# A change to a kernel

A Trainium2 kernel in raw Bass. Each change is traced through the code before it is run; then its result is given, and at the end why.

## The inputs

From the reference program:

~~~python
kernel_name = 'mk_pixart_seq_d4_seqx_r4_77e580'
~~~

The reference program's inputs, by name, type and shape:

~~~text
x: float32 [4, 1024, 256]
cond_1024: float32 [4, 256]
ctx_1024: float32 [4, 77, 256]
mask_BxS2_ik0: int32 [4, 77]
L0_xcond_ln_gamma: float32 [256]
L0_xcond_ln_beta: float32 [256]
L0_xcond_Wq: float32 [256, 256]
L0_xcond_Wk: float32 [256, 256]
L0_xcond_Wv: float32 [256, 256]
L0_xcond_router_W: float32 [768, 3]
L0_xcond_router_b: float32 [3]
L0_xcond_e_w1: float32 [3, 768, 512]
L0_xcond_e_b1: float32 [3, 512]
L0_xcond_e_w2: float32 [3, 512, 256]
L0_xcond_e_b2: float32 [3, 256]
L0_xcond_gate_w1: float32 [768, 256]
L0_xcond_gate_b1: float32 [256]
L0_xcond_gate_w2: float32 [256, 256]
L0_xcond_gate_b2: float32 [256]
L0_xcond_out_w: float32 [256, 256]
L0_xcond_out_b: float32 [256]
L1_xcond_ln1_g: float32 [256]
L1_xcond_ln1_b: float32 [256]
L1_xcond_ln3_g: float32 [256]
L1_xcond_ln3_b: float32 [256]
L1_xcond_ln2_g: float32 [256]
L1_xcond_ln2_b: float32 [256]
L1_xcond_sa_wq: float32 [256, 256]
L1_xcond_sa_bq: float32 [256]
L1_xcond_sa_wk: float32 [256, 256]
L1_xcond_sa_bk: float32 [256]
L1_xcond_sa_wv: float32 [256, 256]
L1_xcond_sa_bv: float32 [256]
L1_xcond_sa_wo: float32 [256, 256]
L1_xcond_sa_bo: float32 [256]
L1_xcond_ca_wq: float32 [256, 256]
L1_xcond_ca_bq: float32 [256]
L1_xcond_ca_wk: float32 [256, 256]
L1_xcond_ca_bk: float32 [256]
L1_xcond_ca_wv: float32 [256, 256]
L1_xcond_ca_bv: float32 [256]
L1_xcond_ca_wo: float32 [256, 256]
L1_xcond_ca_bo: float32 [256]
L1_xcond_tp_w: float32 [256, 768]
L1_xcond_tp_b: float32 [768]
L1_xcond_w1: float32 [256, 1024]
L1_xcond_b1: float32 [1024]
L1_xcond_w2: float32 [1024, 256]
L1_xcond_b2: float32 [256]
L2_xcond_adaln_w: float32 [256, 1536]
L2_xcond_adaln_b: float32 [1536]
L2_xcond_qkv_w: float32 [256, 768]
L2_xcond_qkv_b: float32 [768]
L2_xcond_sa_proj_w: float32 [256, 256]
L2_xcond_sa_proj_b: float32 [256]
L2_xcond_q_w: float32 [256, 256]
L2_xcond_q_b: float32 [256]
L2_xcond_kv_w: float32 [256, 512]
L2_xcond_kv_b: float32 [512]
L2_xcond_ca_proj_w: float32 [256, 256]
L2_xcond_ca_proj_b: float32 [256]
L2_xcond_fc1_w: float32 [256, 1024]
L2_xcond_fc1_b: float32 [1024]
L2_xcond_fc2_w: float32 [1024, 256]
L2_xcond_fc2_b: float32 [256]
L3_xcond_Wq: float32 [256, 256]
L3_xcond_bq: float32 [256]
L3_xcond_Wkv: float32 [256, 512]
L3_xcond_bkv: float32 [512]
L3_xcond_Wp: float32 [256, 256]
L3_xcond_bp: float32 [256]
L3_xcond_Wss_q: float32 [256, 512]
L3_xcond_bss_q: float32 [512]
L3_xcond_Wss_kv: float32 [256, 512]
L3_xcond_bss_kv: float32 [512]
~~~

## The kernel

This version passes the check below. Parts that the changes do not touch are left out, as marked.

~~~python
from contextlib import ExitStack
import concourse.bass as bass
from concourse import mybir
F32 = mybir.dt.float32
F32R = mybir.dt.float32r
I32 = mybir.dt.int32
ACT = mybir.ActivationFunctionType
ALU = mybir.AluOpType
AX = mybir.AxisListType
P = 128
B, N, D, S = 4, 1024, 256, 77
KC = D // P
NT = N // P
HALF = 512
NH = N // HALF
TPH = HALF // P
HEADS, HD = 16, 16
GH = 4
GROUPS = HEADS // GH
SP_ = S + 1
E, RH = 3, 512
SW = SP_ + E
RM = E * RH // P
GM = D // P
# ... lines 25 to 33 stand in the diff
SCALE = HD ** -0.5
COLS = [("L0_ln_gamma", 2), ("L0_ln_beta", 2), ("L0_e_b1", RM), ("L0_gate_b1", GM),
        ("L1_ln1_g", 2), ("L1_ln1_b", 2), ("L1_ln3_g", 2), ("L1_ln3_b", 2), ("L1_ln2_g", 2), ("L1_ln2_b", 2),
# ... lines 37 to 39 left out
COL, NCOL = {}, 0
# ... lines 41 to 47 left out
class Marks:
    def __init__(self, known=None):
        self.known, self.count, self.at, self.bank = known, {}, {}, {}
        self.start, self.now = {}, None
    def add(self, sem, step=None, by=1):
        self.count[sem.name] = self.count.get(sem.name, 0) + by
        if step is not None:
            assert (sem.name, self.now, step) not in self.at, step
            self.at[sem.name, self.now, step] = self.count[sem.name]
        return by
# ... lines 58 to 64 left out
    def upto(self, loop, it, sem, steps):
        if self.known is None:
            return it + 1
        k = self.known
        if not steps:
            return k.start[loop, it, sem.name]
        return max(k.at[sem.name, (loop, it) if (sem.name, (loop, it), step) in k.at else None, step] for step in steps)
    def put(self, step, bank):
        self.bank[self.now, step] = bank
    def where(self, step):
        return 0 if self.known is None else self.known.bank[self.now, step]
MODULES = [("L1sa", "self"), ("L1ca", "cross"), ("L1mlp", "mlp"), ("L2sa", "self"), ("L2ca", "cross"), ("L2mlp", "mlp"),
           ("L3ca", "cross")]
KIND = dict(MODULES)
def pass_schedule():
# ... lines 80 to 84 left out
    def self_lead(tag):
        first = tag == "L1sa"
        put(tag, ("T", 0), *[("load",)] * first, ("P", "q", 0, 0), ("P", "k", 0, 0), ("N", 1), ("T", 1),
# ... lines 88 to 93 stand in the diff
                    maxima += [("A", g, n, t, j) for i in range(2) for t in range(TPH) for j in (i, 2 + i)]
                    maxima += [("both", g, n, TPH - 1)]
                    last = [("M", g, n)]
                    continue
# ... lines 98 to 112 stand in the diff
            while taken < len(maxima) and (maxima[taken][0] != "A" or sum(m[0] == "A" for m in maxima[:taken]) < upto):
                put(tag, maxima[taken])
# ... lines 115 to 121 left out
        end = len(units)
# ... lines 123 to 158 left out
    def cross_lead(tag, before):
        first, then = projections("q", 0)
# ... lines 161 to 185 left out
        last = maxima[24:] + [("M", 0, 1)]
# ... lines 187 to 210 left out
    def mlp(tag, follow):
# ... lines 212 to 219 left out
    for i, (tag, kind) in enumerate(MODULES):
        follow = MODULES[i + 1][0] if i + 1 < len(MODULES) else None
        before = MODULES[i - 1][0] if i and MODULES[i - 1][1] == "self" else None
# ... lines 223 to 231 left out
PASS = pass_schedule()
# ... lines 233 to 237 left out
def stacked(e, lo, hi):
    return slice(STACK * e + lo, STACK * e + hi)
# ... lines 240 to 242 left out
def stacks_for(tag, engine, g, n, j):
    cross = KIND[tag] == "cross"
    pairs, halves = ((2 * g, 2 * g + 1), (0,)) if cross else ((2 * g + j // 2,), (j % 2,))
    return [(tag,) + stack for k in PASS if k[:2] == (tag, "K") for _, pair, stack, by in stack_pairs(*k[2:])
            if by == engine and pair in pairs and (k[5] in halves if k[3] == "k" else k[5] == n)]
def constant_rows(row):
    import numpy as np
# ... lines 250 to 261 stand in the diff
                    for row in places[part]:
                        for d in range(HD):
                            out[(2 * pp + e) * HD + d, SEL[which] + part * (PAIRS // KC) + pp, STACK * e + row + d] = 1.0
    return out
def build(nc, T, M):
    ctx = ExitStack()
    with ctx:
        at = [16512]
        def place(name, shape, dt=F32, offset=None):
            size = 4
            for d in shape[1:]:
                size *= d
            size = -(-size // 32) * 32
            if offset is None:
                offset = at[0]
                at[0] += size
            return nc.alloc_sbuf_tensor_at(name, shape, dt, offset=offset)
        def sem(name):
            return ctx.enter_context(nc.semaphore(name))
        r1 = at[0]
        qs = place("qs", [P, PAIRS, N], F32R)
        ks = place("ks", [P, PAIRS, N], F32R)
        kz = place("kz", [P, PAIRS, 2, SP_], F32R, offset=at[0] - 4 * PAIRS * N)
        behind = at[0] - 4 * PAIRS * N + 4 * PAIRS * 2 * SP_ + 4 * 32
        W1h = place("W1h", [P, KC, FF], F32R, offset=behind)
        W2h = place("W2h", [P, FM, D], F32R, offset=behind + 4 * KC * FF)
        hTl = place("hTl", [P, KC, N], F32R, offset=behind + 4 * KC * FF + 4 * FM * D)
        assert behind + 4 * KC * FF + 4 * FM * D + 4 * KC * N <= at[0]
        hidh = place("hidh", [P, NH, FM, HALF], F32R, offset=r1)
        r1_end, at[0] = at[0], r1
# ... lines 292 to 302 left out
        at[0] = r1_end
        r2 = at[0]
        probs = place("probs", [P, 4, GH, HALF])
        r2_end, at[0] = at[0], r2
        qh = place("qh", [P, KC, N], F32R)
        ql = place("ql", [P, KC, N], F32R)
# ... lines 309 to 314 stand in the diff
        at[0] = r2
        hidh0 = place("hidh0", [P, 2, 4, HALF], F32R)
        hidl0 = place("hidl0", [P, 2, 4, HALF], F32R)
        assert at[0] <= r2_end
        at[0] = r2
# ... lines 320 to 325 left out
        at[0] = r2_end
# ... lines 327 to 336 left out
        whole = place("whole", [P, 4, HALF], offset=at[0] - 4 * NT * D)
# ... lines 338 to 344 left out
        wT = place("wT", [P, N], offset=at[0] - 4 * N)
        sg = place("sg", [P, 2, 2, D])
        mrow = place("mrow", [P, N], offset=at[0] - 4 * N)
# ... lines 348 to 353 stand in the diff
        sskv = place("sskv", [P, KC, 2 * D], offset=at[0] - 4 * (RM * P + D + E + 5))
        W2ol = place("W2ol", [P, RM, D], F32R)
        kv0T = place("kv0T", [P, 2 * KC, SP_])
# ... lines 357 to 361 left out
        at[0] = after_slots
        xin = place("xin", [P, NT, D])
        ident = place("ident", [P, P])
        sel = place("sel", [P, NSEL + 1, P], F32R)
        cols = place("cols", [P, NCOL])
# ... lines 367 to 387 left out
        row = [rows_now[:, i * D:(i + 1) * D] for i in range(6)]
        grow, rrow = row[0], row[1]
        st = small[:, 0:6 * NT].rearrange("p (t k) -> p t k", k=6)
        mv = small[:, 48:48 + 2 * NT].rearrange("p (t k) -> p t k", k=2)
# ... lines 392 to 397 stand in the diff
        rmx, rs, rrs = place("rmx", [P, NT]), place("rs", [P, NT]), place("rrs", [P, NT])
        mods = place("mods", [P, 16])
# ... lines 400 to 404 left out
        ps = ctx.enter_context(nc.psum_tensor("ps", [P, 8, HALF], F32))
# ... lines 406 to 409 left out
        W1 = slot[2][:].rearrange("p (c n) -> p c n", c=KC)
        W2 = slot[3][:].rearrange("p (c n) -> p c n", c=FM)
        mm_done, act_done, dve_done, pool_done = sem("mm_done"), sem("act_done"), sem("dve_done"), sem("pool_done")
        constants_loaded = sem("constants_loaded")
        experts_loaded = {name: sem(f"experts_{name}_loaded") for name in ("kv", "q", "fold", "tokens", "in", "out")}
        xin_loaded, residual_loaded, conditions_loaded = sem("xin_loaded"), sem("residual_loaded"), sem("conditions_loaded")
        slot_loaded = [sem(f"slot{i}_loaded") for i in range(4)]
# ... lines 417 to 422 stand in the diff
        block = ctx.enter_context(nc.Block())
        def col(name, c):
            return cols[:, COL[name] + c:COL[name] + c + 1]
        ATT = {
# ... lines 427 to 437 left out
        SLOT_OF.update(L1mlp=slot_loaded[2], L2mlp=slot_loaded[2])
# ... lines 439 to 448 left out
        ROWS_AT = {"sa_bo": 0, "ca_bo": 1, "b2": 2, "g_sa": 3, "sa_proj_b": 4, "g_ff": 5, "fc2_b": 6}
        OUTPUT_OF = {"sa_bo": (("L1_sa_bv", 0), 0), "sa_proj_b": (("L2_qkv_b", 4), 1)}
        LOADED = 16
# ... lines 452 to 457 stand in the diff
        def whole_of(name):
            same_half = [k for k in PASS if k[:2] == name[:2] and k[4] == name[4]]
            i = same_half.index(name)
            return 2 * name[4] + i % 2, same_half[i - 2] if i >= 2 else None
# ... lines 462 to 464 left out
        def _(sp):
            sp.dma_start(ident[:], T["ident"]).then_inc(constants_loaded, LOADED)
            sp.dma_start(router[:], wide(T["router_W"])).then_inc(constants_loaded, LOADED)
            sp.dma_start(cols[:], T["cols"]).then_inc(constants_loaded, LOADED)
            sp.dma_start(rows[:], T["rows"]).then_inc(constants_loaded, LOADED)
            sp.dma_start(eb2T[:], wide(T["e_b2T"])).then_inc(constants_loaded, LOADED)
            sp.dma_start(sel_in[:], T["sel"]).then_inc(constants_loaded, LOADED)
# ... lines 472 to 492 left out
            sp.wait_ge(mm_done, M.upto("blocks", 0, mm_done, ()))
            sp.wait_ge(pool_done, M.upto("blocks", 0, pool_done, ()))
            for k, n in enumerate(("wq", "wk", "wv", "wo")):
                sp.dma_start(w256(0, k), wide(T[f"L1_sa_{n}"])).then_inc(slot_loaded[0], M.add(slot_loaded[0], ("L1sa", k), LOADED))
            for it in M.passes("blocks"):
                def upto(sem, *steps):
                    return M.upto("blocks", it, sem, steps)
# ... lines 500 to 502 left out
                sp.wait_ge(pool_done, upto(pool_done))
                sp.dma_start(rows_now[:, 0:5 * D], T["rows_of"][it][:, 0:5 * D].to_broadcast([P, 5 * D])
                             ).then_inc(rows_loaded, M.add(rows_loaded, None, LOADED))
                r = ROW["ca_proj_b"]
                sp.dma_start(row[5][:], T["rows"][r:r + 1, :].to_broadcast([P, D])).then_inc(rows_loaded, M.add(rows_loaded, "first", LOADED))
# ... lines 508 to 515 stand in the diff
                        sp.wait_ge(act_done, upto(act_done, (tag,) + step))
                        for e in range(2):
                            sp.dma_start(qs[stacked(e, MAXROW, MAXROW + 1), 0:w // 2, n * HALF:(n + 1) * HALF].bitcast(F32),
                                         mrow[e:w:2, z * HALF:(z + 1) * HALF]
                                         ).then_inc(maxima_stacked[0][n], M.add(maxima_stacked[0][n], (tag, e), LOADED))
                def send_maxima(tag, g, n, t):
                    z, landed = maxima_of(tag, g, n)[0], maxima_stacked[g][n]
                    sp.wait_ge(dve_done, upto(dve_done, (tag, "both", g, n, t)))
                    at_column = n * HALF + t * P
                    for j in range(GH):
# ... lines 526 to 533 stand in the diff
                        elif kind == "M":
                            z, landed = maxima_of(tag, g, n)[0], maxima_stacked[g][n]
                            sp.wait_ge(act_done, upto(act_done, (tag, "M", g, n)))
                            for j in range(GH):
                                sp.dma_start(qs[stacked(j % 2, MAXROW, MAXROW + 1), 2 * g + j // 2, half].bitcast(F32),
                                             mrow[TPH * j:TPH * (j + 1), z * HALF:z * HALF + P]
                                             ).then_inc(landed, M.add(landed, (tag, j - GH + 2), LOADED))
                        elif kind == "O" and g < GROUPS - 1:
                            sp.wait_ge(act_done, upto(act_done, (tag, "O", g, n)))
# ... lines 543 to 547 left out
                            if (g, n) == (0, 0):
                                sp.wait_ge(pool_done, upto(pool_done, *[k for k in PASS if k[:2] == (tag, "P")]))
# ... lines 550 to 556 left out
                        elif kind == "W":
                            sp.wait_ge(weights_stored[n], upto(weights_stored[n], (tag, g)))
                            if g == 2:
                                sp.wait_ge(pool_done, upto(pool_done, (tag, "Q", 1, n)))
# ... lines 561 to 565 left out
                sp.wait_ge(pool_done, upto(pool_done, ("row", "L1sa")))
                sp.dma_start(xin[:], T["x0"][it + 1].rearrange("(t p) d -> p t d", p=P)).then_inc(x_loaded, M.add(x_loaded, None, LOADED))
                sp.wait_ge(mm_done, upto(mm_done, ("L1sa", "o", 3)))
                sp.dma_start(w256(0, 0, 768), wide(T["L2_qkv_w"])).then_inc(slot_loaded[0], M.add(slot_loaded[0], ("L2sa", 0), LOADED))
                sp.dma_start(w256(0, 3), wide(T["L2_sa_proj_w"])).then_inc(slot_loaded[0], M.add(slot_loaded[0], ("L2sa", 3), LOADED))
                stack_maxima("L1ca")
                sp.wait_ge(mm_done, upto(mm_done, ("L1ca", "o", 3)))
# ... lines 573 to 582 stand in the diff
                             ).then_inc(rows_loaded, M.add(rows_loaded, None, LOADED))
                sp.dma_start(row[2][:], T["rows"][r:r + 1, :].to_broadcast([P, D])).then_inc(rows_loaded, M.add(rows_loaded, "second", LOADED))
                send_outputs("L2sa")
                sp.wait_ge(mm_done, upto(mm_done, ("L2sa", "o", 3)))
                for k, n in enumerate(("wq", "wk", "wv", "wo")):
                    sp.dma_start(w256(0, k), wide(T[f"L1_sa_{n}"])).then_inc(slot_loaded[0], M.add(slot_loaded[0], None, LOADED))
                stack_maxima("L2ca")
                sp.wait_ge(mm_done, upto(mm_done, ("L2mlp", "up", NH - 1, FM - 1)))
                sp.dma_start(w256(2, 0), wide(T["L3_Wq"])).then_inc(slot_loaded[2], M.add(slot_loaded[2], ("L3ca", 0), LOADED))
                sp.dma_start(w256(2, 1, 512), wide(T["L3_Wkv"])).then_inc(slot_loaded[2], M.add(slot_loaded[2], ("L3ca", 1), LOADED))
                sp.dma_start(w256(2, 3), wide(T["L3_Wp"])).then_inc(slot_loaded[2], M.add(slot_loaded[2], ("L3ca", 3), LOADED))
                stack_maxima("L3ca")
        @block.tensor
        def _(pe):
            owner = {}
            ring = [0]
            def mm(out, lhsT, rhs, start=True, stop=True):
                return pe.matmul(out, lhsT, rhs, start=start, stop=stop)
# ... lines 601 to 697 left out
                def upto(sem, *steps):
                    return M.upto("experts", it, sem, steps)
# ... lines 700 to 804 left out
            for it in M.passes("blocks"):
# ... lines 806 to 809 left out
                def upto(sem, *steps):
                    return M.upto("blocks", it, sem, steps)
                weights_used, entered, scored = set(), set(), set()
                for name in PASS:
# ... lines 814 to 816 left out
                    if tag in ATT:
                        _, wq, wk, wv, wo, *_ = ATT[tag]
                        src = {"L3ca": kvT}.get(tag, ctxT if cross else hT)
# ... lines 820 to 851 left out
                        rings["single"] += 1
                        return (2 + rings["single"] % 4,)
# ... lines 854 to 860 stand in the diff
                        for c in range(KC):
                            b, banks = small()
                            _, act_was, dve_was = take((ln, "T", n, c), act=(ln, "hT", n, c), banks=banks)
# ... lines 864 to 870 left out
                    if kind == "cT":
                        b, banks = small()
                        _, act_was, dve_was = take(name, act="kvT", banks=banks)
# ... lines 874 to 877 left out
                    elif kind == "P":
                        which, c, n = step[1:]
                        w, rows_in, kn = (wq, hT, HALF) if which == "q" else (wk, src, SP_ if cross else HALF)
# ... lines 881 to 886 left out
                    elif kind == "V":
# ... lines 888 to 891 left out
                        for i in range(1 if cross else 2):
                            t = 2 * t2 + i
                            for k in range(KC):
# ... lines 895 to 901 stand in the diff
                        stacks = stack_pairs(who, which, c, n)
                        pe.wait_ge(pool_done, upto(pool_done, (tag, "P", which, c, n)))
# ... lines 904 to 906 left out
                        for pp, pair, stack, by in stacks:
                            b, act_was, dve_was = take((tag,) + stack, banks=single(), **{by: (tag,) + stack})
                            banks.append(b)
# ... lines 910 to 921 stand in the diff
                        g, n, t, j = step[1:]
                        a, banks = small()
                        _, act_was, dve_was = take(name, dve=name, banks=banks)
                        pe.wait_ge(act_done, upto(act_done, *stacks_for(tag, "act", g, n, j), *act_was))
                        pe.wait_ge(dve_done, upto(dve_done, *stacks_for(tag, "dve", g, n, j), *dve_was))
                        tt = slice((TPH * n + t) * P, (TPH * n + t + 1) * P)
                        if cross:
                            for pair in (2 * g, 2 * g + 1):
# ... lines 930 to 938 stand in the diff
                        z, w, _, _ = maxima_of(tag, g, n)
                        a, banks = small()
                        _, act_was, dve_was = take(name, act=name, banks=banks)
                        pe.wait_ge(act_done, upto(act_done, *act_was))
                        last = (tag, "A", GROUPS - 1, n, TPH - 1, 0) if cross else (tag, "both", g, n, TPH - 1)
                        pe.wait_ge(dve_done, upto(dve_done, last, *dve_was))
# ... lines 945 to 949 left out
                    elif kind == "S":
# ... lines 951 to 953 left out
                        if cross:
                            b = 2 + 2 * (rings["wide"] % 2)
                            rings["wide"] += 1
                            _, act_was, dve_was = take(name, act=name, banks=(b, b + 1))
# ... lines 958 to 962 left out
                        half = slice(n * HALF, (n + 1) * HALF)
                        if cross:
                            for e in range(2):
# ... lines 966 to 972 stand in the diff
                        full = (tag, "PV", g, n, kt)
                        u = buffer_of(full)
# ... lines 975 to 980 left out
                        elif kt == 0 and (kind == "PVh" or not halved):
                            out = (tag, "O", g, n)
                            _, act_was, dve_was = take(full, banks=(7,), **{"dve" if by_dve(*out) else "act": out})
                            pe.wait_ge(dve_done, upto(dve_done, *dve_was))
                        pe.wait_ge(act_done, upto(act_done, (tag, "S", g, n, kt, GH - (2 if cross else 1)), (tag, "V", 0 if cross else kt // 2), *act_was))
# ... lines 986 to 990 left out
                    elif kind == "OT":
                        g, n = step[1:]
                        a, banks = small()
                        _, act_was, dve_was = take(name, dve=(tag, "tok", g, n), banks=banks)
# ... lines 995 to 1000 left out
                    elif kind == "aT":
                        n, c = step[1:]
                        a, banks = small()
                        _, act_was, dve_was = take(name, banks=banks, **{"dve" if by_dve(*name) else "act": name})
# ... lines 1005 to 1020 left out
                    elif kind == "o":
                        t2 = step[1]
                        a, banks = small()
                        _, act_was, dve_was = take(name, dve=(tag, "x", t2), banks=banks)
# ... lines 1025 to 1047 left out
        def _(act):
# ... lines 1049 to 1112 left out
                def upto(sem, *steps):
                    return M.upto("experts", it, sem, steps)
# ... lines 1115 to 1171 left out
            GELU = {"L1mlp": (ACT.Gelu, "L1_b1"), "L2mlp": (ACT.Gelu_apprx_tanh, "L2_fc1_b")}
            for it in M.passes("blocks"):
                def upto(sem, *steps):
                    return M.upto("blocks", it, sem, steps)
                for name in PASS:
# ... lines 1177 to 1179 left out
                    if tag in ATT:
                        bq, bk, bv = ATT[tag][5:]
                    if kind == "load":
                        load_conditions(it, "blocks")
                        act.dma_start(mi[:], T["mask"][it]).then_inc(conditions_loaded, M.add(conditions_loaded, None, LOADED))
# ... lines 1185 to 1193 left out
                    elif kind == "cT":
# ... lines 1195 to 1197 left out
                        for c in range(KC):
                            act.activation(kvT[:, c, 0:S], ps[:, b, c * S:(c + 1) * S], ACT.Identity, bias=mod3[:, 6 + c:7 + c],
                                           scale=mod3[:, 4 + c:5 + c]).then_inc(act_done, M.add(act_done, ("kvT", c)))
                            act.activation(kvT[:, c, S:SP_], ps[:, b, (c + 1) * S - 1:(c + 1) * S], ACT.Identity, bias=mod3[:, 6 + c:7 + c],
# ... lines 1202 to 1211 stand in the diff
                                       bias=col(bias[0], bias[1] + c)).then_inc(act_done, M.add(act_done, name))
                    elif kind == "V":
                        t2, i = step[1], 1 if cross else 2
                        src = ps[0:kw, M.where(name), 0:i * D].rearrange("p (i h d) -> p i h d", i=i, d=HD)
                        act.wait_ge(mm_done, upto(mm_done, name))
                        act.activation(v[0:kw, 2 * t2:2 * t2 + i, :, 0:2 * HD:2], src, ACT.Copy).then_inc(act_done, M.add(act_done, name))
                    elif kind == "K":
                        which, n = step[2], step[4]
                        for _, pair, stack, by in stack_pairs(*step[1:]):
# ... lines 1221 to 1226 left out
                            elif cross:
                                if tag != "L3ca":
                                    act.wait_ge(dve_done, upto(dve_done, (tag, "zero")))
# ... lines 1230 to 1235 left out
                    elif kind == "M":
                        g, n = step[1:]
                        z, w, _, _ = maxima_of(tag, g, n)
                        act.wait_ge(mm_done, upto(mm_done, name))
                        k, m = (w, HALF) if cross else (TPH * GH, P)
                        act.activation(mrow[0:k, z * HALF:z * HALF + m], ps[0:k, M.where(name), 0:m], ACT.Copy
                                       ).then_inc(act_done, M.add(act_done, name))
# ... lines 1243 to 1248 stand in the diff
                        else:
                            src, dst = ps[:, M.where(name), :], probs[:, u % 4, j, :]
# ... lines 1251 to 1257 left out
                    elif kind == "O" and not cross and not by_dve(*name):
                        g, n = step[1:]
                        act.wait_ge(mm_done, upto(mm_done, (tag, "PV", g, n, NT - 1)))
                        if g:
                            act.wait_ge(outputs_moved[n], upto(outputs_moved[n], (tag, g - 1)))
                            act.wait_ge(sums_moved[n], upto(sums_moved[n], (tag, g - 1, GH - 1)))
# ... lines 1264 to 1272 left out
                    elif kind == "up":
                        n, m = step[1:]
                        func, bias = GELU[tag]
# ... lines 1276 to 1288 left out
        def _(dve):
            def stats(upto, tag, t, src):
                dve.bn_stats(st[:, t, :], src[:, t, :]).then_inc(dve_done, M.add(dve_done, (tag, "st", t)))
# ... lines 1292 to 1299 left out
            def normalise(upto, tag, h, src):
                dve.wait_ge(pool_done, upto(pool_done, (tag, "rstd", h)))
                for t in range(TPH * h, TPH * h + TPH):
                    dve.tensor_scalar(tok[:, t, :], src[:, t, :], mv[:, t, 0:1], rstd[:, t:t + 1], ALU.subtract, ALU.mult
# ... lines 1304 to 1309 stand in the diff
            dve.wait_ge(dve_done, 1)
            def before(sem, *steps):
# ... lines 1312 to 1317 left out
            for i in range(RM // 2):
                dve.wait_ge(act_done, before(act_done, ("W2oh", i)))
                part = slice(2 * i, 2 * i + 2)
                dve.tensor_tensor(W2ol[:, part, :], ps[:, M.where(("W2o", i)), :].rearrange("p (i d) -> p i d", i=2), W2oh[:, part, :].bitcast(F32),
                                  ALU.subtract).then_inc(dve_done, M.add(dve_done, ("W2ol", i)))
# ... lines 1323 to 1334 left out
            for i, parts in enumerate(MODULATED):
                dve.wait_ge(mm_done, before(mm_done, ("modulated", i)))
                b = M.where(("modulated", i))
                for j, (w, n, names) in enumerate(parts):
                    src, at_row = ps[0:B, b, j * D:(j + 1) * D], ROWS_AT[names[-1]]
# ... lines 1340 to 1359 left out
                def upto(sem, *steps):
                    return M.upto("experts", it, sem, steps)
# ... lines 1362 to 1465 left out
                def upto(sem, *steps):
                    return M.upto("blocks", it, sem, steps)
# ... lines 1468 to 1590 left out
        def _(pool):
# ... lines 1592 to 1609 left out
                def upto(sem, *steps):
                    return M.upto("experts", it, sem, steps)
# ... lines 1612 to 1622 left out
            for it in M.passes("blocks"):
                def upto(sem, *steps):
                    return M.upto("blocks", it, sem, steps)
                for name in PASS:
# ... lines 1627 to 1643 left out
                        pool.tensor_tensor(x[:], xin[:] if tag == "L1sa" else x[:], row[ROW_OF[tag]][:].unsqueeze(1).to_broadcast([P, NT, D]), ALU.add
                                           ).then_inc(pool_done, M.add(pool_done, ("row", tag)))
                    elif kind == "Q":
# ... lines 1647 to 1650 left out
                        both = hT[r, g // 2, n * HALF:(n + 1) * HALF]
                        pool.tensor_tensor(both, both, weights(n, r), ALU.mult).then_inc(pool_done, M.add(pool_done, name))
                    elif kind == "T" and KIND[tag] == "mlp":
                        split_tokens(upto, ln, hTl, step[1])
                    elif kind == "up":
                        n, m = step[1:]
                        pool.wait_ge(act_done, upto(act_done, name))
                        pool.tensor_tensor(hidl[:, n, m, :], hid[:, n, m, :], hidh[:, n, m, :].bitcast(F32), ALU.subtract
                                           ).then_inc(pool_done, M.add(pool_done, name))
                    elif kind == "split":
                        w, hi, lo, loaded = (W1, W1h, W1l, slot_loaded[2]) if step[1] == "W1" else (W2, W2h, W2l, slot_loaded[3])
                        pool.wait_ge(loaded, upto(loaded, tag))
                        if step[1] == "W1":
                            before = MODULES[[m for m, _ in MODULES].index(tag) - 2][0]
                            pool.wait_ge(mm_done, upto(mm_done, (before, "S", GROUPS - 1, NH - 1, NT - 1, GH - 1)))
                        pool.tensor_tensor(hi[:], w, zero.unsqueeze(2).to_broadcast(w.shape), ALU.add).then_inc(pool_done, M.add(pool_done, name + ("hi",)))
                        pool.wait_ge(pool_done, upto(pool_done, name + ("hi",)))
# ... lines 1668 to 1677 stand in the diff
    import numpy as np
    import concourse.bacc as bacc
    from concourse.bass_utils import run_bass_kernel_spmd
    def given(name):
        for full in (name, name.replace("_", "_xcond_", 1)):
            if full in inputs:
                return np.asarray(inputs[full])
        raise KeyError(name)
# ... lines 1686 to 1692 stand in the diff
    rows = np.stack([given("L0_out_b"), given("L0_gate_b2"), given("L1_sa_bo"), tp_b[0], tp_b[1], tp_b[2], given("L1_ca_bo"),
                     given("L1_b2"), given("L2_sa_proj_b"), ada[2], ada[5], given("L2_ca_proj_b"), given("L2_fc2_b"),
                     given("L3_bp"), router_b])
    ctx, cond, mask = given("ctx_1024"), given("cond_1024"), given("mask_BxS2_ik0")
    twice = np.concatenate([ctx, ctx[:, S - 1:S]], axis=1)
    arrays = {
# ... lines 1699 to 1703 left out
    for n in ("L0_Wk", "L0_Wv", "L0_e_w1", "L0_gate_w1", "L0_gate_w2", "L0_out_w", "L1_sa_wq", "L1_sa_wk", "L1_sa_wv",
              "L1_sa_wo", "L1_ca_wq", "L1_ca_wk", "L1_ca_wv", "L1_ca_wo", "L1_tp_w", "L1_w1", "L1_w2", "L2_adaln_w", "L2_qkv_w",
# ... lines 1706 to 1711 stand in the diff
        T = {n: nc.dram_tensor(f"in_{n}", a.shape, mybir.dt.from_np(a.dtype), kind="ExternalInput").ap() for n, a in arrays.items()}
        T["x0"] = nc.dram_tensor("x_after_block0", (B + 1, N, D), F32, kind="Internal").ap()
# ... lines 1714 to 1724 left out
~~~

## The check

Each version is built for the chip and then run in the instruction-level simulator with its race detector on. The run must end, and the outputs must be finite and agree with the reference within bounds. A version can fail by a data race, a semaphore race, a deadlock, NaN or inf, wrong values, a read of memory that it has not written, or a refusal by the build. The simulator fills memory that was never written with NaN and refuses most reads of bytes that still belong to an earlier tile. The race detector takes semaphore waits and drains, with what follows from them, as order. Queue order serves between TensorE's matmuls and transposes, except in the row-tile case below; on another engine it does not order a compute instruction's write after an earlier compute instruction's read, whatever the distance. It also counts as data races, when nothing orders them, two engines on one PSUM bank and 32-partition quadrant, reads included; two matmuls from different row tiles of one tiling mode into one bank and quadrant; and two Pool instructions in which different Q7 cores both read or both write the same 16 partitions, the cores being counted from each operand's start partition. A wait on an engine's compute instruction covers its earlier compute instructions. Most reads of SBUF or PSUM bytes last written under another tensor's name are refused, padding included.

## Change 1, to the kernel above

~~~diff
--- before.py
+++ after.py
@@ -25,9 +25,11 @@
 FF = 4 * D
 FM = FF // P
 STACK = 64
-MAXROW = 32
-MASKROW = 33
+MAXROW = 48
+MASKROW = 49
+PLACES = {"q": ((0, 16), (32,)), "k": ((0, 32), (16,))}
 PAIRS = HEADS // 2
+PROBS_KEPT = 2
 NSEL = 2 * 2 * (PAIRS // KC)
 SEL = {"q": 0, "k": NSEL // 2}
 MASKED = -1.0e30
@@ -88,6 +90,7 @@
             ("K", "dd--", "q", 0, 0), ("K", "aa--", "k", 0, 0), *[("mask",)] * first)
     def self_attention(tag, follow):
         maxima, last = [], []
+        moves = [("X", 2, which, e) for e in range(2) for which in "qk"]
         for g in range(GROUPS):
             for n in range(NH):
                 if (g, n) == (0, 0):
@@ -98,15 +101,15 @@
                 for t in range(TPH):
                     maxima += [("A", g, n, t, 0)] + last + [("A", g, n, t, j) for j in range(1, GH)]
                     last = [("both", g, n, t)]
+                    if g < 2:
+                        last += moves[:2]
+                        moves = moves[2:]
         maxima += last
-        def pair_of(which, c, n, first, who="a"):
-            return ("K", 2 * who + "--" if first else "--" + 2 * who, which, c, n)
-        beside = {2: [("P", "k", 0, 1)], 4: [("P", "q", 0, 1)], 6: [("V", 0), pair_of("k", 0, 1, True)],
-                  8: [pair_of("q", 0, 0, False)], 9: [pair_of("k", 0, 0, False)], 10: [("P", "q", 1, 0)], 11: [pair_of("k", 0, 1, False)],
-                  12: [("P", "k", 1, 0), pair_of("q", 0, 1, True)], 13: [pair_of("q", 0, 1, False)], 14: [("P", "q", 1, 1)],
-                  15: [pair_of("q", 1, 0, True, "A")], 16: [("P", "k", 1, 1)], 17: [pair_of("q", 1, 0, False, "A"), pair_of("k", 1, 0, True, "A")],
-                  18: [pair_of("k", 1, 0, False, "A"), pair_of("q", 1, 1, True, "A")],
-                  19: [pair_of("q", 1, 1, False, "A"), pair_of("k", 1, 1, True, "A")], 20: [pair_of("k", 1, 1, False, "A"), ("add",)]}
+        def pair_of(which, n):
+            return ("K", "aa--", which, 0, n)
+        beside = {2: [("P", "k", 0, 1)], 4: [("P", "q", 0, 1)], 6: [pair_of("k", 1)], 8: [pair_of("q", 1)],
+                  9: [("X", 1, which, e) for e in range(2) for which in "qk"] + [("V", 0)], 11: [("P", "q", 1, 0)], 13: [("P", "k", 1, 0)],
+                  15: [("P", "q", 1, 1)], 17: [("P", "k", 1, 1), ("add",)]}
         taken = 0
         def more(upto):
             nonlocal taken
@@ -250,12 +253,20 @@
     out = np.zeros((P, 1), np.float32)
     out[[row, STACK + row]] = 1.0
     return out
+def heads_apart(a, blocks):
+    import numpy as np
+    columns = np.arange(a.shape[-1])
+    for block in range(blocks):
+        for first, heads in ((P // 2, GH), (P, 2 * GH)):
+            at = block * D + first
+            columns[at:at + heads * HD] = at + np.arange(heads * HD).reshape(heads, HD).T.ravel()
+    return a[..., columns]
 def selections():
     import numpy as np
     out = np.zeros((P, NSEL + 1, P), np.float32)
     for pp in range(PAIRS // KC):
         out[2 * HD * pp, NSEL, [MASKROW, STACK + MASKROW]] = 1.0
-    for which, places in (("q", ((0, 16), (48,))), ("k", ((0, 48), (16,)))):
+    for which, places in PLACES.items():
         for part in range(2):
             for pp in range(PAIRS // KC):
                 for e in range(2):
@@ -309,6 +320,8 @@
         kh = place("kh", [P, KC, N], F32R)
         kl = place("kl", [P, KC, N], F32R)
         assert at[0] <= r2_end
+        kept = {(which, 0): [place(f"{which}0{part}", [P, N], F32R, offset=r2 + 4 * (PROBS_KEPT * GH * HALF + (2 * i + k) * N))
+                             for k, part in enumerate("hl")] for i, which in enumerate("qk")}
         at[0] = r2
         hidl = place("hidl", [P, NH, FM, HALF], F32R, offset=r2)
         hid = place("hid", [P, NH, FM, HALF])
@@ -348,6 +361,8 @@
         W1l = place("W1l", [P, KC, FF], F32R, offset=at[0] + 2 * 4 * 2048)
         W2l = place("W2l", [P, FM, D], F32R, offset=at[0] + 3 * 4 * 2048)
         hTl0 = place("hTl0", [P, KC, N], F32R, offset=at[0])
+        kept.update({(which, 1): [place(f"{which}1{part}", [P, N], F32R, offset=at[0] + 4 * (2 * 2048 + (2 * i + k) * N))
+                                  for k, part in enumerate("hl")] for i, which in enumerate("qk")})
         slot = [place(f"slot{i}", [P, 2048]) for i in range(4)]
         after_slots, at[0] = at[0], at[0] - 3 * 4 * 2048
         u0 = place("u0", [P, RM * P + D + E])
@@ -392,6 +407,7 @@
         ve, rstd, nhalf = small[:, 64:72], small[:, 72:80], small[:, 80:88]
         zero = small[:, 88:89]
         nmx, es, rc4 = small[:, 102:110], small[:, 110:118], small[:, 118:126]
+        ones = place("ones", [P, PAIRS // KC * N // P])
         lg = place("lg", [P, NT, E])
         qs_rows, ks_rows = (cols[:, COL[n]:COL[n] + 1] for n in ("qs_rows", "ks_rows"))
         rc = place("rc", [P, TPH * GH])
@@ -417,6 +433,7 @@
         modulation_loaded, conditions4_loaded, modulation_stored = sem("modulation_loaded"), sem("conditions4_loaded"), sem("modulation_stored")
         mods_loaded, rows_loaded, x_loaded = sem("mods_loaded"), sem("rows_loaded"), sem("x_loaded")
         maxima_stacked = [[sem(f"maxima_{g}_{n}_stacked") for n in range(NH)] for g in range(GROUPS)]
+        group_moved, heads_moved = sem("group_moved"), sem("heads_moved")
         outputs_moved, sums_moved = ([sem(f"{what}_{n}_moved") for n in range(NH)] for what in ("outputs", "sums"))
         weights_stored, weights_spread = ([sem(f"weights_{n}_{what}") for n in range(NH)] for what in ("stored", "spread"))
         x_stored, out_stored = sem("x_stored"), [sem(f"out{t2}_stored") for t2 in range(4)]
@@ -452,6 +469,14 @@
         def wide(src):
             return src.rearrange("(c p) n -> p c n", p=P)
         UNITS = {tag: [k for k in PASS if k[:2] == (tag, "PV")] for tag in ATT}
+        def parts_of(tag, which, c):
+            hi, lo = (qh, ql) if which == "q" else (kh, kl)
+            return kept[which, c] if KIND[tag] == "self" else (hi[:, c], lo[:, c])
+        def heads_of(tag, which, part, e):
+            c, first = (0, P // 2) if part == 1 else (1, 0)
+            dst, pairs = (qs, ks)[which == "k"], slice(PAIRS // KC // 2, PAIRS // KC) if part == 1 else slice(PAIRS // KC, PAIRS)
+            return [(dst[stacked(e, row, row + HD), pairs, :].bitcast(F32), tile[first + e:P:2, :].bitcast(F32))
+                    for tile, rows_at in zip(parts_of(tag, which, c), PLACES[which]) for row in rows_at]
         def buffer_of(name):
             tag, _, g, n, kt = name[:5]
             return UNITS[tag].index((tag, "PV", g, n, kt)) % 4
@@ -508,8 +533,6 @@
                 sp.dma_start(mods[:], T["mods_of"][it]).then_inc(mods_loaded, M.add(mods_loaded, "mods", LOADED))
                 for k, n in enumerate(("wq", "wk", "wv", "wo")):
                     sp.dma_start(w256(1, k), wide(T[f"L1_ca_{n}"])).then_inc(slot_loaded[1], M.add(slot_loaded[1], ("L1ca", k), LOADED))
-                sp.dma_start(W1, wide(T["L1_w1"])).then_inc(slot_loaded[2], M.add(slot_loaded[2], "L1mlp", LOADED))
-                sp.dma_start(W2, wide(T["L1_w2"])).then_inc(slot_loaded[3], M.add(slot_loaded[3], "L1mlp", LOADED))
                 def stack_maxima(tag):
                     for n in range(NH):
                         z, w, _, step = maxima_of(tag, 0, n)
@@ -526,8 +549,27 @@
                         sp.dma_start(qs[stacked(j % 2, MAXROW, MAXROW + 1), 2 * g + j // 2, at_column:at_column + P].bitcast(F32),
                                      mx[:, z, 0, TPH * j + t:TPH * j + t + 1]
                                      ).then_inc(landed, M.add(landed, (tag, j - GH + 2) if t == TPH - 1 else None, LOADED))
+                def send_heads(tag, part, which, e):
+                    moved, c = group_moved if part == 1 else heads_moved, part - 1
+                    end = (tag, part) if (which, e) == ("k", 1) else None
+                    for n in range(NH):
+                        sp.wait_ge(pool_done, upto(pool_done, (tag, "P", which, c, n)))
+                    if which == "k":
+                        pairs = slice(PAIRS // KC // 2, PAIRS // KC) if part == 1 else slice(PAIRS // KC, PAIRS)
+                        sp.dma_start(ks[stacked(e, MAXROW, MAXROW + 1), pairs, :].bitcast(F32), ones[0:(pairs.stop - pairs.start) * N // 32, :]
+                                     ).then_inc(moved, M.add(moved, None, LOADED))
+                    for i, (dst, src) in enumerate(heads_of(tag, which, part, e)):
+                        sp.dma_start(dst, src).then_inc(moved, M.add(moved, end if i == 2 else None, LOADED))
+                    if part == 2 and end:
+                        sp.wait_ge(heads_moved, upto(heads_moved, end))
+                        for dst, s, name in (W1, 2, {"L1sa": "L1_w1", "L2sa": "L2_fc1_w"}[tag]), (W2, 3, {"L1sa": "L1_w2", "L2sa": "L2_fc2_w"}[tag]):
+                            then = tag[:2] + "mlp"
+                            sp.dma_start(dst, wide(T[name])).then_inc(slot_loaded[s], M.add(slot_loaded[s], then, LOADED))
                 def send_outputs(tag):
-                    for _, kind, g, n, *rest in [k for k in PASS if k[0] == tag and k[1] in ("both", "M", "O", "R", "W")]:
+                    for _, kind, g, n, *rest in [k for k in PASS if k[0] == tag and k[1] in ("both", "M", "O", "R", "W", "X")]:
+                        if kind == "X":
+                            send_heads(tag, g, n, *rest)
+                            continue
                         half, rows_of = slice(n * HALF, (n + 1) * HALF), slice(g % 2 * (P // 2), (g % 2 + 1) * (P // 2))
                         if kind == "both" and (g, n) != (0, 0):
                             send_maxima(tag, g, n, rest[0])
@@ -573,10 +615,6 @@
                 sp.dma_start(w256(1, 0), wide(T["L2_q_w"])).then_inc(slot_loaded[1], M.add(slot_loaded[1], ("L2ca", 0), LOADED))
                 sp.dma_start(w256(1, 1, 512), wide(T["L2_kv_w"])).then_inc(slot_loaded[1], M.add(slot_loaded[1], ("L2ca", 1), LOADED))
                 sp.dma_start(w256(1, 3), wide(T["L2_ca_proj_w"])).then_inc(slot_loaded[1], M.add(slot_loaded[1], ("L2ca", 3), LOADED))
-                sp.wait_ge(mm_done, upto(mm_done, ("L1mlp", "up", NH - 1, FM - 1)))
-                sp.dma_start(W1, wide(T["L2_fc1_w"])).then_inc(slot_loaded[2], M.add(slot_loaded[2], "L2mlp", LOADED))
-                sp.wait_ge(mm_done, upto(mm_done, ("L1mlp", "o", 3)))
-                sp.dma_start(W2, wide(T["L2_fc2_w"])).then_inc(slot_loaded[3], M.add(slot_loaded[3], "L2mlp", LOADED))
                 sp.wait_ge(pool_done, upto(pool_done, ("row", "L1mlp")))
                 r = ROW["bp"]
                 sp.dma_start(rows_now[:, 0:2 * D], T["rows_of"][it][:, 5 * D:7 * D].to_broadcast([P, 2 * D])
@@ -854,7 +892,7 @@
                     if kind in ("P", "V") and tag not in weights_used:
                         weights_used.add(tag)
                         pe.wait_ge(SLOT_OF[tag], upto(SLOT_OF[tag], LAST_LOAD[tag]))
-                    if kind in ("begin", "load", "mask", "N", "add", "O", "R", "W", "Q", "both", "zero", "context", "out", "split"):
+                    if kind in ("begin", "load", "mask", "N", "add", "O", "R", "W", "Q", "both", "zero", "context", "out", "split", "X"):
                         continue
                     if kind == "T":
                         n = step[1]
@@ -895,7 +933,7 @@
                                 ins = mm(ps[0:kw, b, i * D:(i + 1) * D], src[:, k, t * P:t * P + kw], wv[:, k, :], k == 0, k == KC - 1)
                     elif kind == "K":
                         who, which, c, n = step[1:]
-                        hi, lo = (qh, ql) if which == "q" else (kh, kl)
+                        hi, lo = parts_of(tag, which, c)
                         kn = SP_ if cross and which == "k" else HALF
                         part = slice(n * HALF, n * HALF + kn)
                         masked = tag == "L1ca" and which == "k"
@@ -910,12 +948,12 @@
                             pe.wait_ge(act_done, upto(act_done, *act_was))
                             pe.wait_ge(dve_done, upto(dve_done, *dve_was))
                             r = slice(0, P) if who.isupper() else slice(2 * HD * pp, 2 * HD * (pp + 1))
-                            mm(ps[:, b, 0:kn], sel[r, SEL[which] + pp, :], hi[r, c, part], True, False)
+                            mm(ps[:, b, 0:kn], sel[r, SEL[which] + pp, :], hi[r, part], True, False)
                         for (pp, pair, stack, by), b in zip(stacks, banks):
                             r = slice(0, P) if who.isupper() else slice(2 * HD * pp, 2 * HD * (pp + 1))
                             if masked:
                                 mm(ps[:, b, 0:kn], sel[r, NSEL, :], mrowb[r], False, False)
-                            mm(ps[:, b, 0:kn], sel[r, SEL[which] + PAIRS // KC + pp, :], lo[r, c, part], False, True
+                            mm(ps[:, b, 0:kn], sel[r, SEL[which] + PAIRS // KC + pp, :], lo[r, part], False, True
                                ).then_inc(mm_done, M.add(mm_done, (tag,) + stack))
                         continue
                     elif kind == "A":
@@ -930,9 +968,13 @@
                                 o = pair % 2 * 2 * SP_
                                 ins = mm(ps[:, a, o:o + 2 * SP_], qs[:, pair, tt], kz[:, pair])
                         else:
+                            if g == 1:
+                                pe.wait_ge(group_moved, upto(group_moved, (tag, 1)))
+                            elif g > 1:
+                                pe.wait_ge(heads_moved, upto(heads_moved, (tag, 2)))
                             pair, i = 2 * g + j // 2, j % 2
                             for e in range(2):
-                                r = stacked(e, 0, STACK)
+                                r = stacked(e, 0, MAXROW)
                                 ins = mm(ps[:, a + e, :], qs[r, pair, tt], ks[r, pair, i * HALF:(i + 1) * HALF])
                     elif kind == "M":
                         g, n = step[1:]
@@ -966,7 +1008,7 @@
                                 r = stacked(e, 0, STACK) if n * GROUPS + g >= 2 else slice(0, P)
                                 ins = mm(ps[0:kw, b + e, :], kz[r, h // 2, e, 0:kw], qs[r, h // 2, half])
                         else:
-                            r = stacked(h % 2, 0, STACK)
+                            r = stacked(h % 2, 0, MAXROW + 1)
                             ins = mm(ps[:, b, :], ks[r, h // 2, kt * P:(kt + 1) * P], qs[r, h // 2, half])
                     elif kind in ("PV", "PVh"):
                         g, n, kt = step[1:]
@@ -1202,10 +1244,10 @@
                                            scale=mod3[:, 4 + c:5 + c]).then_inc(act_done, M.add(act_done, "kvT" if c == KC - 1 else ("kvT2", c)))
                     elif kind == "P":
                         which, c, n = step[1:]
-                        hi, bias, kn = (qh, bq, HALF) if which == "q" else (kh, bk, SP_ if cross else HALF)
+                        hi, (bias, kn) = parts_of(tag, which, c)[0], (bq, HALF) if which == "q" else (bk, SP_ if cross else HALF)
                         w, used = whole_of(name)
                         act.wait_ge(mm_done, upto(mm_done, name))
-                        act.activation(hi[:, c, n * HALF:n * HALF + kn], ps[:, M.where(name), 0:kn], ACT.Identity, bias=col(bias[0], bias[1] + c))
+                        act.activation(hi[:, n * HALF:n * HALF + kn], ps[:, M.where(name), 0:kn], ACT.Identity, bias=col(bias[0], bias[1] + c))
                         if used:
                             act.wait_ge(pool_done, upto(pool_done, used))
                         act.activation(whole[:, w, 0:kn], ps[:, M.where(name), 0:kn], ACT.Identity,
@@ -1243,6 +1285,8 @@
                     elif kind == "S":
                         g, n, kt, j = step[1:]
                         u = UNITS[tag].index((tag, "PV", g, n, kt))
+                        if not cross and (u, j) == (PROBS_KEPT, 0):
+                            act.wait_ge(group_moved, upto(group_moved, (tag, 1)))
                         act.wait_ge(mm_done, upto(mm_done, name, *UNITS[tag][max(u - 4, 0):max(u - 3, 0)]))
                         if cross:
                             src, dst = ps[0:kw, M.where(name):M.where(name) + 2, :], probs[0:kw, u % 4, j:j + 2, :]
@@ -1304,6 +1348,7 @@
                                       ).then_inc(dve_done, M.add(dve_done, (tag, "xh", t)))
             dve.memset(nhalf, -0.5)
             dve.memset(zero, 0.0)
+            dve.memset(ones[:], 1.0)
             dve.wait_ge(constants_loaded, 6 * LOADED)
             dve.tensor_copy(a0[:, :, SP_:], router[:, 0:KC, :])
             dve.tensor_copy(sel[:], sel_in[:]).then_inc(dve_done, M.add(dve_done))
@@ -1668,10 +1713,10 @@
                         pool.tensor_tensor(lo[:], w, hi[:].bitcast(F32), ALU.subtract).then_inc(pool_done, M.add(pool_done, name))
                     elif kind == "P":
                         which, c, n = step[1:]
-                        hi, lo, kn = (qh, ql, HALF) if which == "q" else (kh, kl, SP_ if cross else HALF)
+                        (hi, lo), kn = parts_of(tag, which, c), SP_ if cross and which == "k" else HALF
                         part = slice(n * HALF, n * HALF + kn)
                         pool.wait_ge(act_done, upto(act_done, name))
-                        pool.tensor_tensor(lo[:, c, part], whole[:, whole_of(name)[0], 0:kn], hi[:, c, part].bitcast(F32), ALU.subtract
+                        pool.tensor_tensor(lo[:, part], whole[:, whole_of(name)[0], 0:kn], hi[:, part].bitcast(F32), ALU.subtract
                                            ).then_inc(pool_done, M.add(pool_done, name))
 _OUT = (B, N, D)
 def kernel(**inputs):
@@ -1686,7 +1731,8 @@
     def again(a):
         return np.concatenate([a, a[B - 1:B]])
     fixed = {"qs_rows": constant_rows(MASKROW), "ks_rows": constant_rows(MAXROW)}
-    cols = np.concatenate([fixed[n].T if n in fixed else given(n).reshape(-1, P) for n, _ in COLS]).T
+    apart = {"L1_sa_bq": 1, "L1_sa_bk": 1, "L2_qkv_b": 2}
+    cols = np.concatenate([fixed[n].T if n in fixed else heads_apart(given(n), apart.get(n, 0)).reshape(-1, P) for n, _ in COLS]).T
     tp_b, ada = given("L1_tp_b").reshape(3, D), given("L2_adaln_b").reshape(6, D)
     router_b = np.zeros((D,), np.float32)
     router_b[0:E] = given("L0_router_b")
@@ -1706,6 +1752,8 @@
               "L2_sa_proj_w", "L2_q_w", "L2_kv_w", "L2_ca_proj_w", "L2_fc1_w", "L2_fc2_w", "L3_Wq", "L3_Wkv", "L3_Wp",
               "L3_Wss_q", "L3_Wss_kv"):
         arrays[n] = given(n)
+    for n, which in (("L1_sa_wq", 1), ("L1_sa_wk", 1), ("L2_qkv_w", 2)):
+        arrays[n] = heads_apart(arrays[n], which)
     arrays = {n: np.ascontiguousarray(a) for n, a in arrays.items()}
     def program(marks):
         nc = bacc.Bacc("TRN2", target_bir_lowering=False, num_devices=1)
~~~

### Trace

Step 1. Hunks in order.
- Constants: MAXROW 32→48, MASKROW 33→49, `PLACES`, `PROBS_KEPT = 2`.
- Schedule: `("X", part, which, e)` entries; self-attention `K` only for the first two pairs.
- Host: `heads_apart` permutes q/k columns; `selections` reads `PLACES`.
- Memory: `kept[which, 0]` inside `probs`, `kept[which, 1]` inside slots 2 and 3, and a `ones` tile.
- New semaphores `group_moved`, `heads_moved`; helpers `parts_of`, `heads_of`.
- SP: `send_heads`; W1/W2 loads move into it, and two mm_done waits go.
- PE: skips X, new A waits, rows cut to MAXROW in A and MAXROW + 1 in S.
- ACT, Pool: `P` uses `parts_of`; ACT waits for `group_moved` at unit 2. DVE: `dve.memset(ones[:], 1.0)`.
- Host: permuted weights and biases.

Step 2. Do the stack rows still pair up? q holds hi at 0 and 16, lo at 32; k holds hi at 0 and 32, lo at 16. The products are hi·hi, hi·lo and lo·hi. Each place is 16 rows, so 48 rows fill 0..47 and row 48 is free for the maximum. A reads `stacked(e, 0, MAXROW)`, 48 rows; S reads 49, which adds q's maximum against k's one. Starts are 0 and 64, legal row-tile positions, and the two A matmuls keep banks a and a+1. The arithmetic agrees.

Step 3. Does the permutation match the DMA? `heads_apart` puts old column at + 16h + d at at + heads·d + h. Chunk 0, first = 64, heads = 4: partition 64 + 4d + h. `tile[64 + e:P:2, :]` gives 32 partitions in order (d, h//2). The destination is 16 rows × pairs 2..3 × 1024, in order (d, pair): 32·1024 elements on both sides. Chunk 1: partition 8d + h, 64 source partitions, against 16 rows × pairs 4..7. Heads 0..3 stay unpermuted in columns 0..63, which the `sel` slices of `K` at 0 and 32 use. Biases take the same permutation; `L2_qkv_b` has two blocks, leaving v alone, and blocks 0 is the identity. Differing shapes with equal counts already occur in the maxima DMAs. Only dim 0 steps partitions, as the Trainium skill's DMA page demands.

Step 4. Are all rows that S and A read written? Pairs 0 and 1 come from `K`: "dd--" and "aa--" in the lead and `pair_of("k", 1)`, `pair_of("q", 1)` later. Pairs 2..7 rows 0..47 get three DMAs per (which, e). ks row 48 gets `ones[0:(pairs.stop - pairs.start) * N // 32, :]`: part 1 is 64 × 32 = 2048 = 2·1024, part 2 is 128 × 32 = 4096 = 4·1024. `ones` is [128, 32], so in bounds. qs row 48 comes from `send_maxima`. Rows 49..63, unwritten in moved pairs, are outside both reads. `ones` is set on DVE before its first dve_done increment; later DVE products feed PE, then ACT, then Pool, whose P increment SP awaits.

Step 5. Do semaphore totals match? Each part runs q0, k0, q1, k1: 3 + 4 + 3 + 4 = 14 DMAs, 224. The mark (tag, part) is set on `i == 2` of (k, 1), the last DMA. The wait is for everything issued so far, so the skill's DMA-page warning about partial counts from overlapping transfers does not bite. The next tag's X follows projections that PE issues after its waits.

Step 6. Could SP block on X before its projections? The X part 2 entries lie in `maxima` at (0, 1): after A(0,1,1,0), the 21st A, come both(0,1,0), X2 q 0, X2 k 0. If the keys of `beside` were PV units, chunk 1 projections at 11..17 would come after S of (0,1) at unit 8, and SP would be stuck with both(0,1,1) unsent. The lines that consume `beside` are left out. The printed data decide the sense: the A list of (0,0) has 16 entries, its second eight need k half 1, and `pair_of("k", 1)` has key 6; A(0,1) begins at 16 and `K` q half 1 has key 8. Keys count A's. `("P", "k", 1, 1)` at 17 therefore precedes the 21st A, and X1 at 9 follows P at 2 and 4. M(0,0), after the 17th A, also precedes X2 in SP order. No cycle is seen.

Step 7. Is the memory under `kept[., 0]` safe? Probs has 8192 floats; buffers 2 and 3 are 4096..8191, exactly four tiles of 1024. Units 0 and 1 use buffers 0 and 1. At (u, j) == (2, 0) ACT waits for `group_moved`, and its mm_done wait covers the earlier `K` reads by PE. For part 1 the moves wait for pool_done of both halves, hence for hi and lo writes.

Step 8. What of the older tenants of buffers 2 and 3? In L2sa they are hidl half 1. ACT's write of q0h waits for its own matmul. Previously kh began at float 4096 too, so P k 0 0 already wrote there, and it is adjacent to P q 0 0 in the lead. Where `mlp` interleaves the lead is left out; a matmul of `o` strictly between those two would be the only trouble.

Step 9. Slots 2 and 3: q1h, q1l fill slot 2 and k1h, k1l slot 3. Before the writes, earlier readers (L3ca weights, W1l, W2l) are PE instructions ahead of P chunk 1, covered by `act.wait_ge(mm_done, upto(mm_done, name))`. No self `K` reads chunk 1. W1 and W2 loads follow `sp.wait_ge(heads_moved, upto(heads_moved, end))` at (k, 1), so all four tiles have been read. The removed waits for L1mlp's up and o are subsumed by that chain. slot_loaded order stays L1mlp, L2mlp, L3ca, with the same mark names; Pool's split waits on them.

Step 10. Are qs and ks free when the moves land? hidh, kz, W1h and hTl overlay them; their PE readers precede the projections that SP awaits through Pool and ACT. Maxima DMAs write row 48, disjoint from A's 48 rows. For g ≥ 1 `stacks_for` yields nothing, and `upto` with no steps returns the start value; the new group waits carry the dependence.

Step 11. Small items. `hi, (bias, kn) = ..., (bq, HALF) if ... else (bk, ...)` parses as a pair. PE skips "X"; other engines' heads of loop are partly left out, but their chains test kinds by name. `ones` costs 128 bytes per partition; the total cannot be formed. Cross modules keep full 64-row stacks, which `K` writes whole with zeros in spare rows.

Step 12. Weighing: no certain fault stands. Residual doubts are the hidden `beside` consumer (deadlock) and the lead's placement after mlp (race). The riskiest new access is ACT's S write over `kept[., 0]` at unit 2 while the head DMAs read it, closed by `act.wait_ge(group_moved, upto(group_moved, (tag, 1)))`. The forecast is a pass.

Verdict before the run: it passes the check (chance of passing: 77 in 100).

### Result

The version passed the check. It also gave the right result on a Trainium2 chip.

## Why change 1 passed

A near version read memory that it had not written, or went out of bounds:

~~~text
RuntimeError: Attempt to read data for sbuf tensor qs_49 (id: 6) accessed memory that's potentially conflicting with
  - qs_moved_51 (line 289, 
~~~

From that version to this one:

~~~diff
--- before.py
+++ after.py
@@ -293,5 +293,4 @@
         qs = place("qs", [P, PAIRS, N], F32R)
         ks = place("ks", [P, PAIRS, N], F32R)
-        moved_to = {"q": place("qs_moved", [P, PAIRS, N], offset=r1), "k": place("ks_moved", [P, PAIRS, N], offset=r1 + 4 * PAIRS * N)}
         kz = place("kz", [P, PAIRS, 2, SP_], F32R, offset=at[0] - 4 * PAIRS * N)
         behind = at[0] - 4 * PAIRS * N + 4 * PAIRS * 2 * SP_ + 4 * 32
@@ -409,4 +408,5 @@
         zero = small[:, 88:89]
         nmx, es, rc4 = small[:, 102:110], small[:, 110:118], small[:, 118:126]
+        ones = place("ones", [P, PAIRS // KC * N // P])
         lg = place("lg", [P, NT, E])
         qs_rows, ks_rows = (cols[:, COL[n]:COL[n] + 1] for n in ("qs_rows", "ks_rows"))
@@ -475,6 +475,6 @@
         def heads_of(tag, which, part, e):
             c, first = (0, P // 2) if part == 1 else (1, 0)
-            dst, pairs = moved_to[which], slice(PAIRS // KC // 2, PAIRS // KC) if part == 1 else slice(PAIRS // KC, PAIRS)
-            return [(dst[stacked(e, row, row + HD), pairs, :], tile[first + e:P:2, :].bitcast(F32))
+            dst, pairs = (qs, ks)[which == "k"], slice(PAIRS // KC // 2, PAIRS // KC) if part == 1 else slice(PAIRS // KC, PAIRS)
+            return [(dst[stacked(e, row, row + HD), pairs, :].bitcast(F32), tile[first + e:P:2, :].bitcast(F32))
                     for tile, rows_at in zip(parts_of(tag, which, c), PLACES[which]) for row in rows_at]
         def buffer_of(name):
@@ -557,5 +557,5 @@
                     if which == "k":
                         pairs = slice(PAIRS // KC // 2, PAIRS // KC) if part == 1 else slice(PAIRS // KC, PAIRS)
-                        sp.dma_start(moved_to["k"][stacked(e, MAXROW, MAXROW + 1), pairs, :], T["ones"][:, 0:(pairs.stop - pairs.start) * N]
+                        sp.dma_start(ks[stacked(e, MAXROW, MAXROW + 1), pairs, :].bitcast(F32), ones[0:(pairs.stop - pairs.start) * N // 32, :]
                                      ).then_inc(moved, M.add(moved, None, LOADED))
                     for i, (dst, src) in enumerate(heads_of(tag, which, part, e)):
@@ -1349,4 +1349,5 @@
             dve.memset(nhalf, -0.5)
             dve.memset(zero, 0.0)
+            dve.memset(ones[:], 1.0)
             dve.wait_ge(constants_loaded, 6 * LOADED)
             dve.tensor_copy(a0[:, :, SP_:], router[:, 0:KC, :])
@@ -1754,5 +1755,4 @@
     for n, which in (("L1_sa_wq", 1), ("L1_sa_wk", 1), ("L2_qkv_w", 2)):
         arrays[n] = heads_apart(arrays[n], which)
-    arrays["ones"] = np.ones((1, PAIRS // KC * N), np.float32)
     arrays = {n: np.ascontiguousarray(a) for n, a in arrays.items()}
     def program(marks):
~~~

The place where this rewrite could most easily break is the direct write of moved heads into the stacks. `send_heads` now fills pairs 2 to 7 by DMA from the list that `heads_of` gives, and PE reads them in A as `qs[r, pair, tt]` and in S as `qs[r, h // 2, half]`, each against `ks[r, ...]`. The deciding rule comes from the check as stated: most reads of SBUF or PSUM bytes last written under another tensor's name are refused.

The near version wrote through `moved_to`, whose `qs_moved` sat at `offset=r1` and `ks_moved` at `r1 + 4 * PAIRS * N`. By the printed `place` calls those are the bytes of `qs` and `ks`. Its message names the read tensor `qs_49` and the conflicting `qs_moved_51`; the reader is likely an A matmul, though the message does not name the instruction.

The passing version keeps the owner's name: `dst, pairs = (qs, ks)[which == "k"], ...` with `dst[...].bitcast(F32)`, and `ks[stacked(e, MAXROW, MAXROW + 1), pairs, :].bitcast(F32)` for k's row 48. The bitcast also matters: the Trainium skill's DMA page says a float32r destination always casts, and casts are SWDGE only, while these DMAs go out from SP. With `.bitcast(F32)` on both sides nothing casts. Order is kept by the `group_moved` and `heads_moved` waits before A. The near version on a chip: not run; the refusal concerns names, so harm there is unlikely.

The trace in hindsight. The forecast was right. Steps 3 to 5 carry it: shapes, row cover and the count of 14 DMAs, 224, recount correctly. No step asked under which name the moved rows are written, which is what the near version's run turned on; step 4 counted writers only.

Step 4 is false in "qs row 48 comes from `send_maxima`" for pairs 0 and 1, first half: `(g, n) != (0, 0)` excludes them, and kind "M" sends that row.

Step 6 inferred the meaning of `beside` keys, whose consumer is left out, and step 8 left the `mlp` interleaving open. The pass shows no deadlock and no reported race in either.

To carry over. When DMAs from SBUF tiles start to fill a tensor that matmuls read under float32r, check that each write goes through that tensor's own name, float32 on both sides (by a bitcast where a side is float32r), rather than through a second tensor placed at the same offset.
